# Two attention blocks with an LSTM-style layer and a gated expert layer

A Trainium2 kernel in raw Bass, and a series of changes to it. Each change is traced through the code, then its result is given.

Five engine programs work on two batches of 512 rows, holding activations in SBUF and products in eight PSUM banks; every order between engines is a semaphore wait. A first part does layer norm, linear attention on the context, and two gated cell steps whose gates are `ACT.Tanh` activations. The second part is softmax attention: PE walks `ITEMS` (turns, query projections, scores, maxima), DVE takes row maxima of the scores, and ACT writes their negated parts into extra rows of `q_s`, so the score matmul of each of the 40 units already subtracts the maximum before `ACT.Exp`. Normalisation, projection, expert gating and expert layers follow, partly interleaved with those units. `keep_busy` issues matmuls whose products nobody uses, to keep PE occupied.

## The inputs

The reference program's inputs, by name, type and shape:

~~~text
x: float32 [2, 512, 128]
ctx_1024: float32 [2, 154, 128]
mask_BxS2_bk0: bool [2, 154]
L0_xattn_Wq: float32 [128, 128]
L0_xattn_bq: float32 [128]
L0_xattn_Wk: float32 [128, 128]
L0_xattn_bk: float32 [128]
L0_xattn_Wv: float32 [128, 128]
L0_xattn_bv: float32 [128]
L0_xattn_Wo: float32 [128, 128]
L0_xattn_bo: float32 [128]
L0_xattn_gamma: float32 [128]
L0_xattn_beta: float32 [128]
L0_ffn_wf: float32 [128, 128]
L0_ffn_uf: float32 [128, 128]
L0_ffn_bf: float32 [128]
L0_ffn_wi: float32 [128, 128]
L0_ffn_ui: float32 [128, 128]
L0_ffn_bi: float32 [128]
L0_ffn_wc: float32 [128, 128]
L0_ffn_uc: float32 [128, 128]
L0_ffn_bc: float32 [128]
L0_ffn_wo: float32 [128, 128]
L0_ffn_uo: float32 [128, 128]
L0_ffn_bo: float32 [128]
L0_ffn_in_c: float32 [128]
L1_xattn_Wq: float32 [128, 128]
L1_xattn_bq: float32 [128]
L1_xattn_Wkv: float32 [128, 256]
L1_xattn_bkv: float32 [256]
L1_xattn_Wo: float32 [128, 128]
L1_xattn_bo: float32 [128]
L1_ffn_Wg: float32 [128, 8]
L1_ffn_bg: float32 [8]
L1_ffn_W1: float32 [8, 128, 256]
L1_ffn_b1: float32 [8, 256]
L1_ffn_W2: float32 [8, 256, 128]
L1_ffn_b2: float32 [8, 128]
~~~

## The kernel

This version passes the check below. Parts that the changes do not touch are left out, as marked.

~~~python
from contextlib import ExitStack
import concourse.bass as bass
from concourse import mybir
P = 128
NB = 2
NJ = 4
T = NJ * P
TK = 154
KB = 32
TKP = P + KB
KR = TK - P
H = 16
HD = P // H
HG = 4
HQ = H // HG
GW = 32
E = 8
HC = 2
EPS_LN = 1e-5
EPS_DEN = 1e-6
MASKED = -1.75 * 2.0 ** 127
QK_SCALE = float(HD) ** -0.5
QB = HG * HD
ROW_ONE = 3 * QB
ROWS_SCORE = ROW_ONE + 1
NMW = 4 * HG
ROWS_ALL = ROW_ONE + NMW
SEL_K = ((0, ROW_ONE), (2 * QB, ROW_ONE))
SEL_Q = ((4 * QB, ROWS_SCORE), (5 * QB, ROWS_SCORE))
SEL_ON = (0, 1, 4, 6)
SEL_W = 8 * QB + 1
# ... lines 32 to 36 left out
ALU = mybir.AluOpType
ACT = mybir.ActivationFunctionType
AX = mybir.AxisListType
W_FFN = ("wf", "wi", "wc", "uf", "ui", "uc", "wo", "uo")
C_BQ0, C_BF, C_BI, C_BC, C_INC, C_BOF, C_BK1, C_BQ1, C_B1 = 0, 1, 2, 3, 4, 5, 6, 7, 8
N_COLS = C_B1 + E * HC
R_BO0, R_GAMMA, R_BETA, R_BO1, R_BG = 0, P, 2 * P, 3 * P, 4 * P
R_BK0, R_BV0, R_BV1 = R_BG + E, R_BG + E + P, R_BG + E + 2 * P
N_ROWS = R_BV1 + P
LN_X, LN_R, LN_X1, LN_X2, LN_X3 = range(5)
N_LN = 5
NJ_DVE = 2
T_NORM0, T_NORM1, T_NORM2, T_NORM3, T_TURN, T_PROJ, T_IN, T_GATE, T_PICK, T_COMB, T_NEXT = range(11)
UNIT_PE = {0: (0, T_NORM0), 1: (0, T_NORM1), 2: (0, T_NORM2), 5: (0, T_NORM3), 6: (0, T_TURN), 8: (0, T_PROJ),
           10: (1, T_NORM0), 13: (0, T_IN), 14: (0, T_GATE), 17: (1, T_NORM1), 18: (0, T_COMB), 21: (1, T_NORM2)}
UNIT_ACT = {6: (0, T_PROJ), 13: (0, T_IN), 15: (0, T_GATE), 18: (0, T_COMB)}
UNIT_DVE = {0: (0, T_NORM0), 1: (0, T_NORM1), 2: (0, T_NORM2), 5: (0, T_NORM3), 8: (0, T_PROJ), 10: (1, T_NORM0),
            12: (0, T_IN), 14: (0, T_GATE), 15: (0, T_PICK), 17: (1, T_NORM1), 21: (1, T_NORM2)}
UNIT_SPREAD = {19: 0, 21: 1, 23: 2}
UNIT_LATE = (13, 18)
TAIL_PE = {(0, 1): T_TURN, (0, 3): T_PROJ, (3, 0): T_IN, (3, 2): T_GATE, (5, 2): T_COMB}
TAIL_ACT = {(0, 1): T_PROJ, (2, 2): T_NEXT, (3, 0): T_IN, (4, 0): T_GATE, (5, 2): T_COMB}
TAIL_DVE = {(0, 3): T_PROJ, (2, 2): T_IN, (3, 3): T_GATE, (4, 2): T_PICK}
LN_X3_UNIT = 10
LAG = 4
KV = 3
KV_OF = (slice(0, 2), slice(2, 3))
def two_blocks(nc, x, ctxt, mask, w_ctx, w_l0, w_ffn, w_l1, cols, rows, w1, w2, b2, out):
    with ExitStack() as ctx:
        def sb(name, shape, dt=F32):
            return ctx.enter_context(nc.sbuf_tensor(name, shape, dt))
        bank = [ctx.enter_context(nc.psum_tensor(f"bank{i}", [P, 512], F32)) for i in range(8)]
        def sem(name):
            return ctx.enter_context(nc.semaphore(name))
# ... lines 71 to 92 left out
        hot = sb("hot", [3 * E, E])
        ident = sb("ident", [P, P])
        ident_b = sb("ident_b", [P, P], BF16)
        by_group = sb("by_group", [P, P])
        wk_g = sb("wk_g", [P, P])
        wq_g = sb("wq_g", [P, P])
        bias_g = sb("bias_g", [P, 2])
        head_of = sb("head_of", [P, HG])
        one_row = sb("one_row", [ROWS_SCORE, 1])
        exp_warm = sb("exp_warm", [1, 1])
        ones_r = sb("ones_r", [1, P])
        m_half = sb("m_half", [P, NJ])
        iota_u = sb("iota_u", [P, E], U32)
# ... lines 106 to 130 left out
        q_e = sb("q_e", [P, NB, T])
        q0 = sb("q0", [P, NB, T])
        den = q_e
        rden = q_m
        r_t = sb("r_t", [P, NB, NJ, P])
        x1 = sb("x1", [P, NB, NJ, P])
        z_n = a_n
        z_f = q0
        NPR = 2 * (HG + 1)
        prob = sb("prob", [P, NPR, T])
        g_act = prob[:, 0:NB * 3].rearrange("p (b g) t -> p b g t", b=NB)
        g_f = q_m
        g_i = q_e
# ... lines 144 to 153 left out
        NH = 2 * HC
        NEC = 3
# ... lines 156 to 290 left out
        wq_ready = sem("wq_ready")
        bias_g_ready = sem("bias_g_ready")
        q_ones = sem("q_ones")
        q_moved = [sem(f"q_moved{m}") for m in range(1, NB * HQ)]
        q_hi = sem("q_hi")
        q_lo = sem("q_lo")
        q_mm = sem("q_mm")
        q_ready = sem("q_ready")
        score_mm = sem("score_mm")
        max_taken = sem("max_taken")
        nm_parts = sem("nm_parts")
        nm_tr = sem("nm_tr")
        nm_f_ready = sem("nm_f_ready")
# ... lines 304 to 341 left out
        UPB = H + HQ
        UNITS = [(hq, i) for hq in range(HQ) for i in range(HG + 1)]
        UNITS_ALL = NB * UPB
        RING = (0, 1, 6, 7)
        ST = (0, 1, 6)
        PV = 4
        TB = (2, 3)
        XP = ((4, 5), (2, 3))
        K_BANK = (0, 2, 3)
        K_PAIRS = [range(3 * k, min(3 * k + 3, HQ * NB)) for k in range(3)]
        OUT = ((0, slice(0, NJ), XP[0][1]), (1, slice(0, NJ // 2), XP[1][1]), (1, slice(NJ // 2, NJ), XP[0][0]))
        NM = NB * HQ
        SPM = 2 * NJ
        ITEMS = [("turn", 0), ("proj", 0), ("turn", 1), ("query", 0)]
        ITEMS += [("score", n) for n in range(SPM)] + [("proj", 1)]
        SPARE = dict(zip([("score", SPM + n) for n in range(4)], (ST + (PV,))))
        ITEMS += list(SPARE) + [("max", 0)]
        for m in range(1, NM):
            part = [("score", m * SPM + n) for n in range(SPM)]
            part = [item for item in part if item not in SPARE]
# ... lines 362 to 365 left out
        FIRST = 4
        LAST_MAX = UNITS_ALL - HG - 3
        ALONE = ITEMS.index(("max", 0)) + 1
        HASTE = 5
        PER_UNIT = (2, 2, 2, 2, 1)
# ... lines 371 to 373 left out
        def items_after(u):
            return range(items_upto(u - 1) if u >= 0 else 0, items_upto(u))
        for m in range(NM):
            assert ITEMS.index(("max", m)) < items_upto(m * (HG + 1) - 2 if m else -1)
        ITEM_BANK, BEFORE, LAST = [], [], {}
        for i in range(len(ITEMS)):
# ... lines 380 to 382 left out
            LAST[ITEM_BANK[i]] = i
        def item_bank(kind, m):
            return bank[ITEM_BANK[ITEMS.index((kind, m))]]
        def spread_bank(n):
            return XP[n // E][1]
        LN_ORDER = [(LN_X, 0), (LN_X, 1), (LN_R, 0), (LN_X1, 0), (LN_R, 1), (LN_X1, 1), (LN_X2, 0), (LN_X2, 1),
                    (LN_X3, 0), (LN_X3, 1)]
        def ln_count(n, b):
            return LN_ORDER.index((n, b)) + 1
        def pv_done(u):
            return u // (HG + 1) * 2 + (2 if u % (HG + 1) == HG else 1)
        block = ctx.enter_context(nc.Block())
        @block.sync
        def _(sp):
            def load_x(b):
                sp.dma_start(x_t[:, b], x[b].rearrange("(p j) d -> p j d", j=NJ)).then_inc(ld_x[b], 16)
# ... lines 399 to 416 left out
            for m in range(1, NM):
# ... lines 418 to 422 left out
                for k in range(3):
                    sp.dma_start(q_s[QB * k:QB * k + QB, b, q].bitcast(F32),
                                 q_hl[b][QB * q:QB * q + QB, k % 2].bitcast(F32)).then_inc(q_moved[m - 1], 16)
            for k, (b, tiles, _) in enumerate(OUT):
                sp.wait_ge(res_ready, k + 1)
# ... lines 428 to 430 left out
        def _(pool):
# ... lines 432 to 437 left out
            link(pool.affine_select(out=ident[:], in_=ident[:], compare_op=ALU.not_equal, fill=1.0,
                                    base=0, pattern=[[-1, P]], channel_multiplier=1))
            pool.memset(m_half[:], -0.5).then_inc(consts_ready, 1)
            pool.tensor_copy(ident_b[:], ident[:]).then_inc(consts_ready, 1)
            pool.iota(iota_u[:], pattern=[[1, E]], base=0, channel_multiplier=0).then_inc(consts_ready, 1)
            pool.wait_ge(consts_ready, 3)
            def rstd_of(n, b):
                k = ln_count(n, b)
# ... lines 446 to 451 left out
            def weight_lo(k):
                pool.wait_ge(w_hi, k + 1)
                w, h, lo = (w2_s, w2_h, w2_l) if k < 4 else (w1_s, w1_h, w1_l)
                s = slice(2 * (k % 4), 2 * (k % 4) + 2)
                pool.tensor_tensor(lo[:, s], w[:, s], h[:, s].bitcast(F32), ALU.subtract).then_inc(w_lo, 1)
            def add_rows(dst, src, off, b, done):
                v = row[:, off:off + P].rearrange("p (o d) -> p o d", o=1).broadcast_to([P, NJ, P])
                pool.tensor_tensor(dst[:, b], src[:, b], v, ALU.add).then_inc(done, 1)
            for b in range(NB):
                rstd_of(LN_X, b)
            def in_groups(dst, src):
                return pool.tensor_copy(dst.rearrange("p (q d g) -> p d q g", q=HQ, g=HG),
                                        src.rearrange("p (d q g) -> p d q g", q=HQ, g=HG))
            in_groups(by_group[:], ident[:]).then_inc(by_group_ready, 1)
            pool.memset(sel[:].bitcast(F32), 0.0).then_inc(sel_zero, 1)
            pool.wait_ge(sel_zero, 1)
            for k in SEL_ON:
                pool.tensor_copy(sel[:, :, QB * k:QB * k + QB].rearrange("p q (d g) -> p q d g", g=HG),
                                 ident[:].rearrange("p (q i) -> p q i", q=HQ).rearrange("p q (d g) -> p q d g", g=HG))\
                    .then_inc(sel_ready, 1)
            link(pool.tensor_tensor(hot[:], ident[0:3 * E, 0:E], ident[0:3 * E, E:2 * E], ALU.add))
            pool.tensor_tensor(hot[:], hot[:], ident[0:3 * E, 2 * E:3 * E], ALU.add).then_inc(hot_ready, 1)
            pool.wait_ge(hot_ready, 1)
            pool.wait_ge(sel_ready, len(SEL_ON))
            pool.memset(k_f[ROW_ONE:ROWS_ALL].bitcast(F32), 1.0).then_inc(k_ones, 1)
            pool.wait_ge(k_ones, 1)
            pool.memset(q_s[ROW_ONE:ROWS_SCORE, 0].bitcast(F32), 1.0).then_inc(q_ones, 1)
            pool.wait_ge(q_ones, 1)
            pool.wait_ge(ld_mask, 16)
            pool.memset(mask_u[:, :, TK:TKP], 1).then_inc(mask_pad, 1)
            pool.wait_ge(mask_pad, 1)
            pool.wait_ge(ld_row, 16)
# ... lines 484 to 486 left out
            def w1_less_first(k):
                s = slice(2 * k, 2 * k + 2)
                pool.tensor_tensor(w1_s[:, s], w1_s[:, s], w1_first[:, s], ALU.subtract).then_inc(w1_based, 1)
            pool.wait_ge(k_hi, 1)
            pool.wait_ge(k_full_ready, 1)
            pool.tensor_tensor(k_hl[:, 1], k_full, k_hl[:, 0].bitcast(F32), ALU.subtract).then_inc(k_lo, 1)
            pool.wait_ge(den_ready, 2)
            pool.wait_ge(ld_w1, 32)
# ... lines 495 to 497 left out
            rstd_of(LN_X1, 0)
            rstd_of(LN_R, 1)
            rstd_of(LN_X1, 1)
            pool.wait_ge(ld_w3, 16)
            in_groups(wq_g[:], w3_s[:, 0:P]).then_inc(wq_ready, 1)
            pool.wait_ge(wq_ready, 1)
            pool.wait_ge(cell_ready, 1)
            w1_less_first(2)
            w1_less_first(3)
            pool.wait_ge(w1_based, 4)
            pool.wait_ge(v_pad, 1)
            pool.wait_ge(cell_ready, 2)
            pool.wait_ge(v1_ready, 1)
# ... lines 511 to 518 left out
            pool.wait_ge(kz_ready, 2 * HG)
            pool.memset(q_s[ROW_ONE:ROWS_SCORE, 1].bitcast(F32), 1.0).then_inc(q_ones, 1)
            pool.wait_ge(q_ones, 2)
            for b in range(NB):
                rstd_of(LN_X2, b)
            def maximum_parts(m):
# ... lines 525 to 530 left out
                link(pool.tensor_copy(part[1], rest))
                pool.tensor_tensor(part[2], rest, part[1], ALU.subtract).then_inc(nm_parts, 1)
            for m in range(NM):
                if m == 0:
# ... lines 535 to 541 left out
                if m == 4:
# ... lines 543 to 545 left out
                    link(pool.tensor_copy(b2_part[:, 1], b2_r[:]))
                    pool.tensor_tensor(b2_part[:, 2], b2_r[:], b2_part[:, 1], ALU.subtract).then_inc(b2_ready, 1)
                    pool.wait_ge(b2_ready, 1)
                if m in (1, 5):
# ... lines 550 to 567 left out
        def _(act):
            act.dma_start(ctx_t[:, :, 0:TK], ctxt).then_inc(ld_ctx, 16)
            act.dma_start(wc_s[:], w_ctx).then_inc(ld_wc, 16)
            def copy_out(src, dst, ready, n, done):
                act.wait_ge(ready, n)
                nc.scalar.activation(dst, src, ACT.Copy).then_inc(done, 1)
# ... lines 574 to 578 left out
            def halves(b):
                return bank[b][:, 0:2 * P * (2 - b)].rearrange("p (c h d) -> p c h d", h=2, d=P)
            def keys_values():
                act.wait_ge(kv_mm, 1)
                nc.scalar.activation(k0_m[:, KV_OF[0]], halves(0)[:, :, 0], ACT.Relu, scale=-1.0).then_inc(k0_neg, 1)
                nc.scalar.activation(v0[:, KV_OF[0], 0:P], halves(0)[:, :, 1], ACT.Copy).then_inc(v0_ready, 1)
            def state_out(b):
                copy_out(bank[4 + b][:, 0:P + 1], kv0[:, b], kv0_mm, b + 1, kv0_ready)
# ... lines 587 to 592 left out
            def key_exp(b):
                act.wait_ge(k0_neg, b + 1)
                nc.scalar.activation(k0_e[:, KV_OF[b]], k0_m[:, KV_OF[b]], ACT.Exp, scale=2.0 * b - 1.0).then_inc(k0_exp, 1)
            def query_exp(b):
                act.wait_ge(q0_mm, b + 1)
# ... lines 598 to 601 left out
                act.wait_ge(q0_neg, b + 1)
                nc.scalar.activation(q_e[:, b], q_m[:, b], ACT.Exp, scale=-1.0).then_inc(q0_exp, 1)
            def denominator(b):
                act.wait_ge(kv0_ready, b + 1)
                act.wait_ge(q0_ready, b + 1)
                nc.scalar.activation(den[:, b], q0[:, b], ACT.Identity, bias=eps_den[:],
                                     scale=kv0[:, b, P:P + 1]).then_inc(den_ready, 1)
            act.wait_ge(eps_ready, 1)
            nc.scalar.activation(exp_warm[:], eps_den[0:1, :], ACT.Exp)
# ... lines 611 to 622 left out
            nc.scalar.activation(wk_g[:].rearrange("p (q d g) -> p d q g", q=HQ, g=HG),
                                 wk.rearrange("p (d q g) -> p d q g", q=HQ, g=HG), ACT.Copy,
                                 scale=QK_SCALE).then_inc(wk_scaled, 1)
            query_exp(1)
            denominator(1)
            act.wait_ge(k1_mm, 1)
            nc.scalar.activation(bias_g[:, 0:1], bank[3][:, NB * TKP:NB * TKP + 1], ACT.Copy, scale=QK_SCALE)\
              .then_inc(bias_g_ready, 1)
            nc.scalar.activation(bias_g[:, 1:2], bank[3][:, NB * TKP + 1:NB * TKP + 2], ACT.Copy).then_inc(bias_g_ready, 1)
            act.wait_ge(bias_g_ready, 2)
            nc.scalar.activation(k_hl[:, 0], bank[3][:, 0:NB * TKP], ACT.Identity, bias=bias_g[:, 0:1],
                                 scale=1.0).then_inc(k_hi, 1)
            nc.scalar.activation(k_full, bank[3][:, 0:NB * TKP], ACT.Identity, bias=bias_g[:, 0:1],
                                 scale=1.0).then_inc(k_full_ready, 1)
            copy_out(bank[3][0:E * HC, T - P:T], b1_t[:], k1_mm, 1, b1_ready)
            copy_out(bank[2][:], v1[:].rearrange("p c d -> p (c d)"), v1_mm, 1, v1_ready)
# ... lines 639 to 641 left out
            masked = mask_u[:].rearrange("o b (q k) -> o b q k", q=1).broadcast_to([1, NB, HQ, TKP])
            nc.scalar.activation(k_f[ROW_ONE:ROWS_SCORE], masked, ACT.Copy, scale=MASKED).then_inc(kf_ready, 1)
            for k, pairs in enumerate(K_PAIRS):
                n = len(pairs) * TKP
# ... lines 646 to 649 left out
            def keys_of(g):
                own = head_of[0:ROWS_ALL, g:g + 1]
                nc.scalar.activation(kz[0:ROWS_ALL, :, :, g], k_f[0:ROWS_ALL], ACT.Copy, scale=own)\
                  .then_inc(kz_ready, 1)
                nc.scalar.activation(kz_t[0:ROWS_ALL, :, :, g], k_f[0:ROWS_ALL, :, :, P:TKP], ACT.Copy, scale=own)\
                  .then_inc(kz_ready, 1)
            keys_of(0)
            normalise(LN_X1, 0, lambda b, j: x1[:, b, j], z_n, z_ready_act)
            copy_out(bank[6][:], z_f[:, 0], z_tr, 1, z_f_ready)
            keys_of(1)
            act.wait_ge(ld_wf, 16)
            nc.scalar.activation(uo_half[:], wf_s[:, 7 * P:8 * P], ACT.Copy, scale=0.5).then_inc(uo_ready, 1)
            for step in range(NB):
                bias = gate0 if step == 0 else gate1
                for g in range(3):
                    act.wait_ge(gates_mm, 3 * step + g + 1)
                    nc.scalar.activation(g_act[:, step, g], bank[3 * step + g][:], ACT.Tanh,
                                         bias=bias[:, g:g + 1], scale=1.0 if g == 2 else 0.5).then_inc(gates_act, 1)
                if step == 0:
                    normalise(LN_X1, 1, lambda b, j: x1[:, b, j], z_n, z_ready_act)
# ... lines 670 to 672 left out
            for b in range(NB):
                act.wait_ge(h_mm, b + 1)
                nc.scalar.activation(h_f[:, b], bank[b][:], ACT.Tanh, bias=col[:, C_BOF:C_BOF + 1],
                                     scale=1.0).then_inc(h_act, 1)
                for k in (2 * b, 2 * b + 1):
                    weight_hi(k)
            def pick_copies():
                act.wait_ge(hot_ready, 1)
                nc.scalar.activation(pick_e[:], hot[:].rearrange("p (e o) -> p e o", o=1).broadcast_to([3 * E, E, P]),
                                     ACT.Copy).then_inc(pick_ready, 1)
            def turn_out(b):
                copy_out(item_bank("turn", b)[:], s_f[:, b], s_tr, b + 1, s_f_ready)
            def query_hi(b):
                act.wait_ge(q1_mm, b + 1)
                if b == 1:
                    act.wait_ge(k_mm, len(K_PAIRS))
                nc.scalar.activation(q_hl[b][:, 0], item_bank("proj", b)[:], ACT.Identity, bias=bias_g[:, 1:2],
                                     scale=1.0).then_inc(q_hi, 1)
            def query_out(m):
                act.wait_ge(q_mm, 1)
                nc.scalar.activation(q_s[0:ROWS_SCORE, 0, 0], item_bank("query", 0)[0:ROWS_SCORE], ACT.Identity,
                                     bias=one_row[:], scale=1.0).then_inc(q_ready, 1)
            def max_out(m):
                b, q = divmod(m, HQ)
                src = item_bank("max", m)[ROW_ONE:ROWS_ALL, 0:T // 2].bitcast(BF16)
                copy_out(src, q_s[ROW_ONE:ROWS_ALL, b, q], nm_tr, m + 1, nm_f_ready)
            def item(i):
                kind, m = ITEMS[i]
# ... lines 701 to 708 left out
            def exps(u):
                act.wait_ge(st_mm, u + 1)
                if u >= NPR:
                    act.wait_ge(pv_mm, pv_done(u - NPR))
                nc.scalar.activation(prob[:, u % NPR], bank[ST[u % 3]][:], ACT.Exp).then_inc(prob_ready, 1)
            def group_out(m):
                b, hq = divmod(m, HQ)
                act.wait_ge(pv_mm, pv_done(b * UPB + hq * (HG + 1) + HG))
                nc.scalar.activation(o_ev[b][hq], bank[PV][:], ACT.Copy).then_inc(o_ev_ready, 1)
            def tail(b, piece):
                first = bank[TB[0]][:]
# ... lines 720 to 731 left out
            def scaled_hi(n):
                act.wait_ge(ec_ready, n + 1)
                nc.scalar.activation(ec_h[:, n % NEC], ec[:, n % NEC], ACT.Copy).then_inc(ec_hi, 1)
            def hidden(n, c):
                g = n * HC + c
# ... lines 737 to 780 left out
        def _(pe):
            def transposes(dst, src, done):
                for j in range(NJ):
                    last = pe.transpose(dst[:, j * P:(j + 1) * P], src[:, j], ident[:])
                last.then_inc(done, 1)
            def key_value_bias(b):
                n = 2 - b
                pe.wait_ge(ld_row_k, 16)
                pe.wait_ge(ones_ready, 1)
                rows_kv = row_kv[:, 0:2 * P].rearrange("p (o d) -> p o d", o=1).broadcast_to([1, n, 2 * P])
                pe.matmul(bank[b][:, 0:2 * P * n], ones_r[:], rows_kv, start=True, stop=False)
            def keys_values(b):
                last = pe.matmul(bank[b][:, 0:2 * P], ctx_t[:, b, 0:P], wc_s[:, 0:2 * P], start=False, stop=b == 1)
                if b == 0:
                    pe.wait_ge(ctx_rep_ready, 1)
                    last = pe.matmul(bank[b][:, 2 * P:4 * P], ctx_rep[:, 0:HG].rearrange("p c k -> p (c k)"),
                                     wc_s[:, 0:2 * P], start=False, stop=True)
                last.then_inc(kv_mm, 1)
            def second_values():
                wv = wc_s[:, 2 * P:3 * P]
                bv = row_kv[:, 2 * P:3 * P].rearrange("p (o d) -> p o d", o=1).broadcast_to([1, 4, P])
                pe.matmul(bank[2][:], ones_r[:], bv, start=True, stop=False)
                for b in range(NB):
                    pe.matmul(bank[2][:, b * P:(b + 1) * P], ctx_t[:, b, 0:P], wv, start=False, stop=False)
                for k in range(2):
                    last = pe.matmul(bank[2][:, (2 + k) * P:(3 + k) * P],
                                     ctx_rep[:, k:k + HG].rearrange("p c k -> p (c k)"), wv, start=False, stop=k == 1)
                last.then_inc(v1_mm, 1)
            def turn_a(b):
                pe.wait_ge(consts_ready, 3)
                pe.wait_ge(a_ready, b + 1)
                if b == 0:
                    pe.wait_ge(a_ready_act, 1)
                transposes(bank[6 + b], a_n[:, b], a_tr)
            def queries(b):
                pe.wait_ge(ld_w0, 16)
                pe.wait_ge(a_f_ready, b + 1)
                pe.matmul(bank[6 + b][:], w0_s[:, 0:P], a_f[:, b], start=True, stop=True).then_inc(q0_mm, 1)
            def state(b):
                pe.wait_ge(k0_ready, b + 1)
                pe.wait_ge(v0_ready, b + 1)
                o = bank[4 + b][:, 0:P + 1]
                tail = slice(KB * b, KB * b + KR)
                pe.matmul(o, k0[:, 2 * b], v0[:, 2 * b], start=True, stop=False)
                pe.matmul(o, k0[tail, 1], v0[tail, 1], start=False, stop=True).then_inc(kv0_mm, 1)
            def addends(b):
                pe.wait_ge(kv0_ready, b + 1)
                pe.wait_ge(ld_row, 16)
                pe.wait_ge(ones_ready, 1)
                bo = row[0:1, R_BO0:R_BO0 + P].rearrange("p (o d) -> p o d", o=1).broadcast_to([1, NJ, P])
                pe.matmul(bank[4 + b][:], ones_r[:], bo, start=True, stop=False)
                pe.matmul(bank[4 + b][:], ident[:], a_n[:, b].rearrange("p j d -> p (j d)"), start=False, stop=False)
            def numerator(b):
                pe.wait_ge(kv0_ready, b + 1)
                pe.wait_ge(q0_ready, b + 1)
                pe.matmul(bank[6 + b][:], kv0[:, b, 0:P], q0[:, b], start=True, stop=True).then_inc(num_mm, 1)
            def project(b):
                pe.wait_ge(u_ready, b + 1)
                for j in range(NJ):
                    last = pe.matmul(bank[4 + b][:, j * P:(j + 1) * P], u_f[:, b, j * P:(j + 1) * P],
                                     w0_s[:, P:2 * P], start=False, stop=j == NJ - 1)
                last.then_inc(att0_mm, 1)
            def select(out, windows, q, parts):
                for k, (at, n) in enumerate(windows):
                    mm = pe.matmul(out[0:n], sel[:, q, at:at + n], parts[:, k], start=k == 0, stop=k == 1)
                return mm
            def keys_picked():
                pe.wait_ge(sel_ready, len(SEL_ON))
                pe.wait_ge(k_hi, 1)
                pe.wait_ge(k_lo, 1)
                pe.wait_ge(b1_ready, 1)
                pe.wait_ge(v1_ready, 1)
                for k, pairs in enumerate(K_PAIRS):
                    for i in pairs:
                        q, b = divmod(i, NB)
                        c = i % 3 * TKP
                        last = select(bank[K_BANK[k]][:, c:c + TKP], SEL_K, q, k_hl[:, :, b * TKP:b * TKP + TKP])
                    last.then_inc(k_mm, 1)
            def gate_constants():
                pe.wait_ge(ld_wf, 16)
                for g in range(3):
                    last = pe.matmul(bank[1][:, g:g + 1], wf_s[:, (3 + g) * P:(4 + g) * P], col[:, C_INC:C_INC + 1],
                                     start=True, stop=True)
                last.then_inc(gate_c_mm, 1)
            def turn_z(b):
                pe.wait_ge(z_ready, b + 1)
                pe.wait_ge(z_ready_act, b + 1)
                transposes(bank[6 + b], z_n[:, b], z_tr)
            def keep_busy(n, to):
                rhs = ident_b[:].rearrange("p (o d) -> p o d", o=1).broadcast_to([P, NJ, P])
                for _ in range(n):
                    pe.matmul(bank[to][:].rearrange("p (j d) -> p j d", j=NJ), ident_b[:], rhs, start=True, stop=True)
            pe.wait_ge(consts_ready, 3)
            keep_busy(4, 7)
            key_value_bias(0)
            keep_busy(3, 7)
            pe.wait_ge(ld_ctx, 16)
            pe.wait_ge(ld_wc, 16)
            pe.wait_ge(pad_ready, 1)
            keys_values(0)
            keep_busy(1, 7)
            turn_a(0)
            key_value_bias(1)
            keep_busy(1, 7)
            queries(0)
            keys_values(1)
            keep_busy(2, 7)
            state(0)
            turn_a(1)
            state(1)
            numerator(0)
            queries(1)
            addends(0)
            pe.wait_ge(wk_scaled, 1)
            pe.matmul(bank[3][:, 0:NB * TKP], wk_g[:], ctx_t[:], start=True, stop=True)
            pe.wait_ge(ld_col, 16)
            pe.wait_ge(by_group_ready, 1)
            pe.matmul(bank[3][:, NB * TKP:NB * TKP + 2], by_group[:], col[:, C_BK1:C_BK1 + 2], start=True, stop=True)
            pe.transpose(bank[3][0:E * HC, T - P:T], col[:, C_B1:C_B1 + E * HC], ident[:]).then_inc(k1_mm, 1)
            second_values()
            project(0)
            numerator(1)
            addends(1)
            gate_constants()
            keys_picked()
            keep_busy(4, 6)
            project(1)
            keep_busy(2, 6)
            turn_z(0)
            keep_busy(2, 7)
            pe.wait_ge(gate_c_ready, 1)
            pe.wait_ge(kf_ready, 1 + len(K_PAIRS))
            pe.wait_ge(z_f_ready, 1)
            for g in range(3):
                pe.matmul(bank[g][:], wf_s[:, g * P:(g + 1) * P], z_f[:, 0], start=True, stop=True)\
                  .then_inc(gates_mm, 1)
            pe.wait_ge(gates_act, 1)
            pe.matmul(bank[0][:], wf_s[:, 6 * P:7 * P], z_f[:, 0], start=True, stop=False)
            keep_busy(6, 7)
            turn_z(1)
            pe.wait_ge(cell_ready, 1)
            for g in range(3):
                pe.matmul(bank[3 + g][:], wf_s[:, (3 + g) * P:(4 + g) * P], cell[:, 0], start=True, stop=False)
            pe.wait_ge(z_f_ready, 2)
            for g in range(3):
                pe.matmul(bank[3 + g][:], wf_s[:, g * P:(g + 1) * P], z_f[:, 1], start=False, stop=True)\
                  .then_inc(gates_mm, 1)
            pe.wait_ge(gates_act, 2)
            pe.matmul(bank[1][:], wf_s[:, 6 * P:7 * P], z_f[:, 1], start=True, stop=False)
            pe.wait_ge(uo_ready, 1)
            keep_busy(4, 6)
            pe.wait_ge(cell_ready, 2)
            for b in range(NB):
                pe.matmul(bank[b][:], uo_half[:], cell[:, 1], start=False, stop=True).then_inc(h_mm, 1)
                keep_busy(2, 6 + b)
                pe.wait_ge(h_act, b + 1)
                for j in range(NJ):
                    last = pe.transpose(bank[6 + b][:, j * P:(j + 1) * P], h_f[:, b, j * P:(j + 1) * P], ident[:])
                last.then_inc(h_tr, 1)
            pe.wait_ge(gates_act, 6)
            keep_busy(8, 0)
            pe.wait_ge(ld_w3, 16)
            def turn_in(b):
                if b == 1:
                    keep_busy(5, 0)
                pe.wait_ge(s_ready, b + 1)
                pe.wait_ge(s_ready_act, b + 1)
                transposes(item_bank("turn", b), s_n[:, b], s_tr)
            def project_q(b):
                if b == 0:
                    keep_busy(2, 0)
                pe.wait_ge(s_f_ready, b + 1)
                pe.wait_ge(wq_ready, 1)
                pe.matmul(item_bank("proj", b)[:], wq_g[:], s_f[:, b], start=True, stop=True).then_inc(q1_mm, 1)
            def query(m):
                b, q = divmod(m, HQ)
                if m == 0:
                    keep_busy(2, 0)
                pe.wait_ge(q_lo, b + 1)
                select(item_bank("query", m)[:], SEL_Q, q, q_hl[b]).then_inc(q_mm, 1)
            def scores(n):
                m, i = divmod(n, SPM)
                b, q = divmod(m, HQ)
                j, g = i // 2, i % 2 * 2
                if n == 0:
                    keep_busy(2, 0)
                    pe.wait_ge(q_ready, 1)
                elif i == 0:
                    pe.wait_ge(q_moved[m - 1], 48)
                    pe.wait_ge(q_ones, b + 1)
                if n == 0:
                    pe.wait_ge(kz_ready, 2 * HG)
                pe.matmul(item_bank("score", n)[:, 0:2 * TK].rearrange("p (g k) -> p g k", k=TK),
                          q_s[0:ROWS_SCORE, b, q, j * P:(j + 1) * P], kz[0:ROWS_SCORE, b, q, g:g + 2, 0:TK],
                          start=True, stop=True).then_inc(score_mm, 1)
            def max_turn(m):
                b, q = divmod(m, HQ)
                pe.wait_ge(nm_parts, m + 1)
# ... lines 979 to 982 left out
            def wait_item(i):
                kind, m = ITEMS[i]
                pe.wait_ge({"turn": s_f_ready, "proj": q_lo, "query": q_ready, "score": max_taken,
                            "max": nm_f_ready}[kind], m + 1)
            def item(i):
                if BEFORE[i] is not None:
                    wait_item(BEFORE[i])
                kind, m = ITEMS[i]
                {"turn": turn_in, "proj": project_q, "query": query, "score": scores, "max": max_turn}[kind](m)
            def st(u):
                b, n = divmod(u, UPB)
                hq, i = UNITS[n]
                if u >= 3:
                    pe.wait_ge(prob_ready, u - 2)
                elif ST[u] in LAST:
                    wait_item(LAST[ST[u]])
                if u == 0:
                    keep_busy(2, ST[0])
                pe.wait_ge(nm_f_ready, b * HQ + hq + 1)
                stack = kz[0:ROWS_ALL, b, hq, i, 0:P] if i < HG else kz_t[0:ROWS_ALL, b, hq].rearrange("p g k -> p (g k)")
                pe.matmul(bank[ST[u % 3]][:], stack, q_s[0:ROWS_ALL, b, hq], start=True, stop=True).then_inc(st_mm, 1)
            def pv(u):
                b, n = divmod(u, UPB)
                hq, i = UNITS[n]
                m = b * HQ + hq
                o = bank[PV]
                if i < HG - 1:
                    return
                pe.wait_ge(prob_ready, u + 1)
                if i == HG - 1:
                    if m == 0:
                        pe.wait_ge(v_ready, 1)
                        if PV in LAST:
                            wait_item(LAST[PV])
                    if m >= 1:
                        pe.wait_ge(o_ev_ready, m)
                    for g in range(HG):
                        last = pe.matmul(o[GW * g:GW * g + GW], v_a[:, b, hq * HG + g], prob[:, (u - i + g) % NPR],
                                         start=True, stop=False)
                else:
                    last = pe.matmul(o[:], v_b[:, b, hq], prob[:, u % NPR], start=False, stop=True)
                last.then_inc(pv_mm, 1)
            def tail(b, piece):
                first, second = (bank[i] for i in TB)
                if piece <= T_NORM3:
                    hq = piece - T_NORM0
                    pe.wait_ge(o_ev_ready, b * HQ + hq + 1)
                    if b == 1:
                        if hq < 3:
                            pe.wait_ge(*((o_f_ready, 1), (gap_ready, 1), (comb_f_ready, 1))[hq])
                    if b == 0 and hq < 2:
                        wait_item(LAST[TB[hq]])
                    if hq >= 2:
                        pe.wait_ge(o_normed, b * HQ + hq - 1)
                    for j in range(NJ):
                        last = pe.transpose(bank[TB[hq % 2]][:, j * P:(j + 1) * P],
# ... lines 1039 to 1147 left out
        def _(dve):
# ... lines 1149 to 1153 left out
            def ln_stats(n, b, src):
                for j in range(NJ):
                    last = dve.bn_stats(stats[:, n, b, j], src[:, j])
                link(last)
                for j in range(NJ):
                    last = dve.bn_aggr(mv[:, n, b, j], stats[:, n, b, j])
                link(last)
                dve.tensor_scalar(vare[:, n, b], mv[:, n, b, :, 1], EPS_LN, None, ALU.add).then_inc(var_ready, 1)
                dve.tensor_scalar(neg_mean[:, n, b], mv[:, n, b, :, 0], -1.0, None, ALU.mult).then_inc(mean_ready, 1)
            def ln_apply(n, b, src, dst, tiles=NJ):
                dve.wait_ge(rstd_ready, ln_count(n, b))
                for j in range(tiles):
                    last = dve.scalar_tensor_tensor(out=dst[:, b, j], in0=src[:, b, j], scalar=mv[:, n, b, j, 0:1],
                                                    in1=rstd[:, n, b, j:j + 1].broadcast_to([P, P]),
                                                    op0=ALU.subtract, op1=ALU.mult)
                return last
            def by_tile(ap):
                return ap.rearrange("p (j d) -> p j d", j=NJ)
# ... lines 1172 to 1195 left out
            def halves(b):
                return bank[b][:, 0:2 * P * (2 - b)].rearrange("p (c h d) -> p c h d", h=2, d=P)
# ... lines 1198 to 1238 left out
            def gate_constants():
                dve.wait_ge(gate_c_mm, 1)
                dve.tensor_tensor(gate0[:, 2:3], bank[1][:, 2:3], col[:, C_BC:C_BC + 1], ALU.add)
                dve.tensor_scalar(gate0[:, 0:1], bank[1][:, 0:1], col[:, C_BF:C_BF + 1], 0.5, ALU.add, ALU.mult)
                dve.tensor_scalar(gate0[:, 1:2], bank[1][:, 1:2], col[:, C_BI:C_BI + 1], 0.5, ALU.add, ALU.mult)
                dve.tensor_scalar(gate1[:, 0:2], col[:, C_BF:C_BF + 2], 0.5, None, ALU.mult)
                dve.tensor_copy(gate1[:, 2:3], col[:, C_BC:C_BC + 1])
                dve.tensor_scalar(c0_half[:], col[:, C_INC:C_INC + 1], 0.5, None, ALU.mult).then_inc(gate_c_ready, 1)
# ... lines 1247 to 1263 left out
            def cell_out(step):
                dve.scalar_tensor_tensor(out=cell[:, step], in0=g_i[:, step], scalar=0.5 if step == 0 else 1.0,
                                         in1=g_f[:, step], op0=ALU.mult, op1=ALU.add).then_inc(cell_ready, 1)
                dve.wait_ge(cell_ready, step + 1)
            ln_apply(LN_X, 0, x_t, a_n, NJ_DVE).then_inc(a_ready, 1)
# ... lines 1269 to 1284 left out
            quotient(1)
            ln_apply(LN_X1, 0, x1, z_n, NJ_DVE).then_inc(z_ready, 1)
            gate_constants()
            residual(1)
            centred(1)
            residual_norm(1)
            cell_gates(0)
            ln_apply(LN_X1, 1, x1, z_n, NJ_DVE).then_inc(z_ready, 1)
            cell_out(0)
            values_pad()
            cell_gates(1)
            cell_out(1)
            def second_x2(b):
                dve.wait_ge(h_tr, b + 1)
                dve.tensor_tensor(x2[:, b], by_tile(bank[6 + b][:]), x1[:, b], ALU.add).then_inc(x2_ready, 1)
                dve.wait_ge(x2_ready, b + 1)
            second_x2(0)
            ln_stats(LN_X2, 0, x2[:, 0])
            ln_apply(LN_X2, 0, x2, s_n, NJ - 1).then_inc(s_ready, 1)
            second_x2(1)
            ln_stats(LN_X2, 1, x2[:, 1])
            ln_apply(LN_X2, 1, x2, s_n, NJ - 1).then_inc(s_ready, 1)
            def query_lo(b):
                dve.wait_ge(q_hi, b + 1)
                dve.wait_ge(bias_g_ready, 2)
                dve.scalar_tensor_tensor(out=q_hl[b][:, 1], in0=item_bank("proj", b)[:], scalar=bias_g[:, 1:2],
                                         in1=q_hl[b][:, 0].bitcast(F32), op0=ALU.add, op1=ALU.subtract)\
                   .then_inc(q_lo, 1)
            def maximum(n):
                m, i = divmod(n, SPM)
                b, q = divmod(m, HQ)
                j, g = i // 2, i % 2 * 2
                dve.wait_ge(score_mm, n + 1)
                dve.tensor_reduce(nmax[:, b, q, j, g:g + 2],
                                  item_bank("score", n)[:, 0:2 * TK].rearrange("p (h k) -> p h k", k=TK),
                                  AX.X, ALU.max, negate=True).then_inc(max_taken, 1)
                if n == SPM - 1:
                    whole, rest = nmax[:, b, q], nm_r1[:, b, q]
                    part = [nm_part[:, b, q, :, HG * (1 + k):HG * (2 + k)] for k in range(3)]
                    dve.wait_ge(max_taken, n + 1)
                    link(dve.tensor_copy(part[0], whole))
                    link(dve.tensor_tensor(rest, whole, part[0], ALU.subtract))
                    link(dve.tensor_copy(part[1], rest))
                    dve.tensor_tensor(part[2], rest, part[1], ALU.subtract).then_inc(nm_parts, 1)
            def tail(b, piece):
                first, second = (bank[i] for i in TB)
                if piece <= T_NORM3:
                    hq = piece - T_NORM0
                    dve.wait_ge(o_turned, b * HQ + hq + 1)
                    view = bank[TB[hq % 2]][:].rearrange("p (n c) -> p n c", c=GW)
                    link(dve.reciprocal(rsum[:, b, hq], view[:, :, HD]))
                    f = slice(hq * HG * HD, (hq + 1) * HG * HD)
                    dve.tensor_tensor(o_t[:, b, :, f].rearrange("p j (g d) -> p j g d", d=HD),
                                      view[:, :, 0:HD].rearrange("p (j g) d -> p j g d", j=NJ),
                                      rsum[:, b, hq].rearrange("p (j g o) -> p j g o", j=NJ, o=1)
                                      .broadcast_to([P, NJ, HG, HD]), ALU.mult).then_inc(o_normed, 1)
                    if piece == T_NORM3:
                        dve.wait_ge(o_normed, (b + 1) * HQ)
                        dve.memset(o_done[:], 0.0).then_inc(o_ready, 1)
                elif piece == T_PROJ:
                    dve.wait_ge(att1_mm, b + 1)
                    dve.wait_ge(x2_bo_ready, b + 1)
                    dve.tensor_tensor(x3[:, b], by_tile(second[:]), x2_bo[:, b], ALU.add).then_inc(x3_ready, 1)
                    dve.wait_ge(x3_ready, b + 1)
                    ln_stats(LN_X3, b, x3[:, b])
# ... lines 1350 to 1365 left out
                elif piece == T_PICK:
                    dve.wait_ge(top_ready, b + 1)
                    iota = iota_f[:].rearrange("p (o e) -> p o e", o=1).broadcast_to([P, NJ, E])
                    def pick(k):
                        return top_f[:, b, :, k:k + 1].broadcast_to([P, NJ, E])
# ... lines 1371 to 1384 left out
                    dve.tensor_tensor(comb_part[:, b, :, 2], comb_r[:, b], comb_part[:, b, :, 1],
                                      ALU.subtract).then_inc(comb_ready, 1)
            def scaled(n):
                b = n // E
# ... lines 1389 to 1393 left out
            def hidden_lo(g):
                dve.wait_ge(hid_hi, g + 1)
                dve.scalar_tensor_tensor(out=hid_l[:, g % NH], in0=bank[RING[g % 4]][:], scalar=0.0,
                                         in1=hid_h[:, g % NH].bitcast(F32), op0=ALU.max, op1=ALU.subtract)\
                   .then_inc(hid_lo, 1)
# ... lines 1399 to 1403 left out
            for u in range(-1, UNITS_ALL + LAG):
# ... lines 1405 to 1407 left out
                    scaled(UNIT_SPREAD[u - UPB])
                if u < UNITS_ALL:
                    for i in items_after(u):
                        kind, m = ITEMS[i]
                        if kind == "score":
                            maximum(m)
                        elif kind == "proj":
                            query_lo(m)
            hidden_lo(0)
            tail(1, T_NORM3)
            hidden_lo(1)
            for n in range(NB * E):
                for i in range(HC + 2):
# ... lines 1421 to 1430 left out
def kernel(**inputs):
# ... lines 1432 to 1435 left out
    def by_feature(m):
        return m.reshape(m.shape[:-1] + (H, HD)).swapaxes(-1, -2).reshape(m.shape)
# ... lines 1438 to 1458 left out
    for name, v in laid.items():
        v = np.ascontiguousarray(v)
        arrays[f"in_{name}"] = v
        args.append(nc.dram_tensor(f"in_{name}", v.shape, mybir.dt.from_np(v.dtype), kind="ExternalInput").ap())
    args.append(nc.dram_tensor("out_x", (NB, T, P), F32, kind="ExternalOutput").ap())
# ... lines 1464 to 1467 left out
~~~

## The check

Each version is built for the chip and then run in the instruction-level simulator with its race detector on. The run must end, and the outputs must be finite and agree with the reference within bounds. A version can fail by a data race (a PSUM bank conflict among them), a semaphore race, a deadlock, NaN or inf, wrong values, a read of memory that it has not written, or a refusal by the build. The simulator fills memory that was never written with NaN and refuses most reads of bytes that still belong to an earlier tile.

## Change 1, to the kernel above

~~~diff
--- before.py
+++ after.py
@@ -96,7 +96,7 @@
         by_group = sb("by_group", [P, P])
         wk_g = sb("wk_g", [P, P])
         wq_g = sb("wq_g", [P, P])
-        bias_g = sb("bias_g", [P, 2])
+        bias_g = sb("bias_g", [P, 3])
         head_of = sb("head_of", [P, HG])
         one_row = sb("one_row", [ROWS_SCORE, 1])
         exp_warm = sb("exp_warm", [1, 1])
@@ -134,6 +134,9 @@
         rden = q_m
         r_t = sb("r_t", [P, NB, NJ, P])
         x1 = sb("x1", [P, NB, NJ, P])
+        bias_first = bias_g[0:ROWS_SCORE, 2:3]
+        wq_first = wk_g[:, 0:ROWS_SCORE]
+        on_first = x1[:, NB - 1, NJ - 1, 0:ROWS_SCORE]
         z_n = a_n
         z_f = q0
         NPR = 2 * (HG + 1)
@@ -294,6 +297,10 @@
         q_moved = [sem(f"q_moved{m}") for m in range(1, NB * HQ)]
         q_hi = sem("q_hi")
         q_lo = sem("q_lo")
+        on_first_ready = sem("on_first_ready")
+        bias_first_ready = sem("bias_first_ready")
+        wq_first_ready = sem("wq_first_ready")
+        q_first_hi = sem("q_first_hi")
         q_mm = sem("q_mm")
         q_ready = sem("q_ready")
         score_mm = sem("score_mm")
@@ -352,7 +359,7 @@
         OUT = ((0, slice(0, NJ), XP[0][1]), (1, slice(0, NJ // 2), XP[1][1]), (1, slice(NJ // 2, NJ), XP[0][0]))
         NM = NB * HQ
         SPM = 2 * NJ
-        ITEMS = [("turn", 0), ("proj", 0), ("turn", 1), ("query", 0)]
+        ITEMS = [("turn", 0), ("query", 0), ("proj", 0), ("turn", 1)]
         ITEMS += [("score", n) for n in range(SPM)] + [("proj", 1)]
         SPARE = dict(zip([("score", SPM + n) for n in range(4)], (ST + (PV,))))
         ITEMS += list(SPARE) + [("max", 0)]
@@ -463,6 +470,12 @@
                 return pool.tensor_copy(dst.rearrange("p (q d g) -> p d q g", q=HQ, g=HG),
                                         src.rearrange("p (d q g) -> p d q g", q=HQ, g=HG))
             in_groups(by_group[:], ident[:]).then_inc(by_group_ready, 1)
+            def first_group(dst, src):
+                return pool.tensor_copy(dst[:, 0:ROW_ONE].rearrange("p (k i) -> p k i", k=3),
+                                        src[:, 0:QB].rearrange("p (o i) -> p o i", o=1).broadcast_to([P, 3, QB]))
+            pool.memset(on_first[:, ROW_ONE:ROWS_SCORE], 0.0).then_inc(on_first_ready, 1)
+            pool.wait_ge(by_group_ready, 1)
+            first_group(on_first, by_group).then_inc(on_first_ready, 1)
             pool.memset(sel[:].bitcast(F32), 0.0).then_inc(sel_zero, 1)
             pool.wait_ge(sel_zero, 1)
             for k in SEL_ON:
@@ -501,6 +514,9 @@
             pool.wait_ge(ld_w3, 16)
             in_groups(wq_g[:], w3_s[:, 0:P]).then_inc(wq_ready, 1)
             pool.wait_ge(wq_ready, 1)
+            pool.memset(wq_first[:, ROW_ONE:ROWS_SCORE], 0.0).then_inc(wq_first_ready, 1)
+            first_group(wq_first, wq_g).then_inc(wq_first_ready, 1)
+            pool.wait_ge(wq_first_ready, 2)
             pool.wait_ge(cell_ready, 1)
             w1_less_first(2)
             w1_less_first(3)
@@ -629,6 +645,8 @@
             nc.scalar.activation(bias_g[:, 0:1], bank[3][:, NB * TKP:NB * TKP + 1], ACT.Copy, scale=QK_SCALE)\
               .then_inc(bias_g_ready, 1)
             nc.scalar.activation(bias_g[:, 1:2], bank[3][:, NB * TKP + 1:NB * TKP + 2], ACT.Copy).then_inc(bias_g_ready, 1)
+            nc.scalar.activation(bias_first, bank[3][0:ROWS_SCORE, NB * TKP + 2:NB * TKP + 3], ACT.Identity,
+                                 bias=one_row[:], scale=1.0).then_inc(bias_first_ready, 1)
             act.wait_ge(bias_g_ready, 2)
             nc.scalar.activation(k_hl[:, 0], bank[3][:, 0:NB * TKP], ACT.Identity, bias=bias_g[:, 0:1],
                                  scale=1.0).then_inc(k_hi, 1)
@@ -947,17 +965,15 @@
                 pe.wait_ge(s_ready_act, b + 1)
                 transposes(item_bank("turn", b), s_n[:, b], s_tr)
             def project_q(b):
-                if b == 0:
-                    keep_busy(2, 0)
                 pe.wait_ge(s_f_ready, b + 1)
                 pe.wait_ge(wq_ready, 1)
                 pe.matmul(item_bank("proj", b)[:], wq_g[:], s_f[:, b], start=True, stop=True).then_inc(q1_mm, 1)
-            def query(m):
-                b, q = divmod(m, HQ)
-                if m == 0:
-                    keep_busy(2, 0)
-                pe.wait_ge(q_lo, b + 1)
-                select(item_bank("query", m)[:], SEL_Q, q, q_hl[b]).then_inc(q_mm, 1)
+            def first_query():
+                keep_busy(2, 0)
+                pe.wait_ge(wq_first_ready, 2)
+                pe.wait_ge(s_f_ready, 1)
+                pe.matmul(item_bank("query", 0)[0:ROWS_SCORE], wq_first, s_f[:, 0], start=True, stop=True)\
+                  .then_inc(q_mm, 1)
             def scores(n):
                 m, i = divmod(n, SPM)
                 b, q = divmod(m, HQ)
@@ -988,7 +1004,10 @@
                 if BEFORE[i] is not None:
                     wait_item(BEFORE[i])
                 kind, m = ITEMS[i]
-                {"turn": turn_in, "proj": project_q, "query": query, "score": scores, "max": max_turn}[kind](m)
+                if kind == "query":
+                    first_query()
+                else:
+                    {"turn": turn_in, "proj": project_q, "score": scores, "max": max_turn}[kind](m)
             def st(u):
                 b, n = divmod(u, UPB)
                 hq, i = UNITS[n]
@@ -1304,6 +1323,12 @@
             second_x2(1)
             ln_stats(LN_X2, 1, x2[:, 1])
             ln_apply(LN_X2, 1, x2, s_n, NJ - 1).then_inc(s_ready, 1)
+            def first_query_lo():
+                dve.wait_ge(q_first_hi, 1)
+                mid = slice(QB, 2 * QB)
+                dve.scalar_tensor_tensor(out=q_s[mid, 0, 0], in0=item_bank("query", 0)[mid], scalar=bias_first[mid],
+                                         in1=q_s[mid, 0, 0].bitcast(F32), op0=ALU.add, op1=ALU.subtract)\
+                   .then_inc(q_ready, 1)
             def query_lo(b):
                 dve.wait_ge(q_hi, b + 1)
                 dve.wait_ge(bias_g_ready, 2)
@@ -1411,6 +1436,8 @@
                         kind, m = ITEMS[i]
                         if kind == "score":
                             maximum(m)
+                        elif kind == "query":
+                            first_query_lo()
                         elif kind == "proj":
                             query_lo(m)
             hidden_lo(0)
~~~

The change computes the first query straight from `s_f` with `wq_first`, adds `bias_first` and `first_query_lo`, and moves `("query", 0)` to second place in `ITEMS`. Two things are to be checked: whether `q_first_hi` is incremented so that DVE's wait in `first_query_lo` can end, and whether PE has written column `NB * TKP + 2` of `bank[3]` before ACT reads it into `bias_first`.

The name `q_first_hi` is new with the diff, and two of its lines hold it: the `sem("q_first_hi")` and `dve.wait_ge(q_first_hi, 1)`. ACT's `query_out` still ends in `.then_inc(q_ready, 1)`. The count stays 0, so `first_query_lo` would hold DVE for good. DVE gets there only after `second_x2(0)`, whose `h_tr` needs `h_act` from ACT, and ACT's strict FIFO has that activation behind its new read of `bank[3]`. The read is therefore met first.

`NB * TKP` is 2 × 160 = 320, so `bias_first` is taken from column 322, rows 0 to 96. PE's queue, printed whole up to the `k1_mm` increment, writes `bank[3]` three times: columns 0 to 319 with `wk_g`, columns 320 and 321 with `by_group`, and columns 384 to 511 with the transpose. Pool fills `on_first`, but the diff adds no matmul that uses it.

ACT waits for `k1_mm`, copies columns 320 and 321, then reads column 322, which is PSUM never written. A chip would deliver whatever an earlier kernel left there.

Verdict: it reads memory that it has not written, or goes out of bounds.

Result: the version read memory that it had not written, or went out of bounds.

~~~text
RuntimeError: Attempt to read data for psum tensor bank3 (id: 4) accessed memory that's uninitialized
~~~

## Change 2, to the kernel above

~~~diff
--- before.py
+++ after.py
@@ -954,8 +954,6 @@
                 pe.matmul(item_bank("proj", b)[:], wq_g[:], s_f[:, b], start=True, stop=True).then_inc(q1_mm, 1)
             def query(m):
                 b, q = divmod(m, HQ)
-                if m == 0:
-                    keep_busy(2, 0)
                 pe.wait_ge(q_lo, b + 1)
                 select(item_bank("query", m)[:], SEL_Q, q, q_hl[b]).then_inc(q_mm, 1)
             def scores(n):
~~~

The change removes the two `keep_busy` matmuls into `bank[0]` that PE issued before the wait on `q_lo` in `query(0)`. Two things are to be checked: whether the waits that remain order the `select` matmuls after both halves of `q_hl[0]` are written and their bank is free, and whether no later access of `bank[0]` depends on what those `keep_busy` matmuls wrote.

`keep_busy` consists of `pe.matmul` calls with no `wait_ge` and no `then_inc`, so the removed pair carried no order. `query(0)` keeps `pe.wait_ge(q_lo, b + 1)`, a wait for 1. DVE raises `q_lo` when `query_lo(0)` has written `q_hl[0][:, 1]`, and that instruction follows `dve.wait_ge(q_hi, b + 1)`, which ACT meets on writing `q_hl[0][:, 0]`. One wait thus covers both halves. The bank, `bank[7]`, was last read by DVE in `second_x2(1)`, ahead of `query_lo(0)`, so the wait on `q_lo` covers that read too; `wait_item` does not run here, since no earlier item uses that bank.

The removed pair overwrote 512 columns of `bank[0]`. The `h_mm` product of b = 0 once held there had been read by ACT into `h_f[:, 0]`, and PE waited for `h_act` at 1 long before. The next item is `("score", 0)`, and `scores(0)` opens with its own `keep_busy(2, 0)`, which writes the same 512 columns with `start=True`. Only the two `select` matmuls stand between, and their first has `start=True`. By the skill's PSUM page such a matmul clears the written bits and overwrites, so the removed product is neither added to nor read.

Verdict: it passes the check.

Result: the version passed the check.

## Change 3, to the kernel above

~~~diff
--- before.py
+++ after.py
@@ -992,13 +992,11 @@
             def st(u):
                 b, n = divmod(u, UPB)
                 hq, i = UNITS[n]
+                pe.wait_ge(nm_f_ready, b * HQ + hq + 1)
                 if u >= 3:
                     pe.wait_ge(prob_ready, u - 2)
                 elif ST[u] in LAST:
                     wait_item(LAST[ST[u]])
-                if u == 0:
-                    keep_busy(2, ST[0])
-                pe.wait_ge(nm_f_ready, b * HQ + hq + 1)
                 stack = kz[0:ROWS_ALL, b, hq, i, 0:P] if i < HG else kz_t[0:ROWS_ALL, b, hq].rearrange("p g k -> p (g k)")
                 pe.matmul(bank[ST[u % 3]][:], stack, q_s[0:ROWS_ALL, b, hq], start=True, stop=True).then_inc(st_mm, 1)
             def pv(u):
~~~

The change moves the wait on `nm_f_ready` to the front of `st` and removes the two `keep_busy` matmuls into `bank[ST[0]]` at the first unit. Two things are to be checked: whether the matmul of each `st` still follows both the release of its bank and the arrival of its `q_s` rows, and whether `nm_f_ready` can reach its count without PE work queued behind that wait.

The matmul of `st(u)` writes `bank[ST[u % 3]]`. Its release is `pe.wait_ge(prob_ready, u - 2)`, met when `exps(u - 3)` has read the bank, or `wait_item(LAST[ST[u]])` for the first three units. Rows 96 to 111 of `q_s` come from `max_out(m)`, which raises `nm_f_ready` to m + 1. Both waits still precede the matmul, and counts that only rise may be awaited in either order. The removed pair carried no semaphore; `st(0)` itself has `start=True` and fills 128 rows by 512 columns of `bank[0]`, so `exps(0)` reads nothing the pair left.

Five units belong to each m, so unit 5m + i asks `nm_f_ready` for m + 1. `max_out(m)` needs the item `("max", m)`, which the printed assert places inside `items_upto(-1)` for m = 0 and inside `items_upto` of 5m - 2 otherwise, two units ahead. Between the wait's old and new position PE had only the other wait and the signal-less pair. The PE work ahead of the wait that another engine needs is unchanged, and no circle closes.

Verdict: it passes the check.

Result: the version passed the check.
